# A change to a kernel

A Trainium2 kernel in Tile for eight cores. Each change is traced through the code before it is run; then its result is given, and at the end why.

## The inputs

From the reference program:

~~~python
kernel_name = 'mk_sandwich_d1_jaxref_r8_5f4898'
~~~

The reference program's inputs, by name, type and shape, before any split over the cores:

~~~text
L0_attn_hidden_states: bfloat16 [8, 256, 256]
L0_attn_in_proj_w: bfloat16 [10304, 256]
L0_attn_conv_w: bfloat16 [6144, 4]
L0_attn_conv_b: bfloat16 [6144]
L0_attn_dt_bias: bfloat16 [64]
L0_attn_A_log: bfloat16 [64]
L0_attn_D: bfloat16 [64]
L0_attn_norm_w: bfloat16 [4096]
L0_attn_out_proj_w: bfloat16 [256, 4096]
L0_ffn_gate_w: bfloat16 [8, 256]
L0_ffn_expert_fc1: bfloat16 [8, 176, 256]
L0_ffn_expert_fc2: bfloat16 [8, 176, 256]
L0_ffn_expert_proj: bfloat16 [8, 256, 176]
L0_ffn_shared_fc1: bfloat16 [704, 256]
L0_ffn_shared_fc2: bfloat16 [704, 256]
L0_ffn_shared_proj: bfloat16 [256, 704]
L0_ffn_shared_gate_w: bfloat16 [1, 256]
~~~

## The kernel

This version passes the check below.

~~~python
import concourse.bass as bass
import concourse.tile as tile
from concourse import mybir
from concourse.masks import make_identity
from concourse.kernels.custom_comms.mesh import (
    tile_mesh_allgather_device,
    tile_mesh_alltoall_device,
)
ACT = mybir.ActivationFunctionType
ALU = mybir.AluOpType
BF = mybir.dt.bfloat16
F32 = mybir.dt.float32
ALL = ("core_a", "core_b", "hbm")
GROUPS = [list(range(8))]
EPS = 1e-5
NB, L, HID = 8, 256, 256
H_LOC, P_HD = 8, 64
CH = H_LOC * P_HD
NPH = 4
BPP = NB // NPH
F_E, F_S = 176, 88
NCH = 17
def input_shard_spec():
    return {
        "L0_attn_dt_bias": (ALL,),
        "L0_attn_A_log": (ALL,),
        "L0_attn_D": (ALL,),
        "L0_attn_norm_w": (ALL,),
        "L0_attn_out_proj_w": (None, ALL),
        "L0_ffn_expert_fc1": (ALL, None, None),
        "L0_ffn_expert_fc2": (ALL, None, None),
        "L0_ffn_expert_proj": (None, ALL, None),
        "L0_ffn_shared_fc1": (ALL, None),
        "L0_ffn_shared_fc2": (ALL, None),
        "L0_ffn_shared_proj": (ALL, None),
    }
def flo(a):
    return min(a * 128, 2112 - 128)
def bc(ap, axis, n):
    a = ap.unsqueeze(axis)
    shape = list(a.shape)
    shape[axis] = n
    return a.to_broadcast(shape)
class Kernel:
    def __init__(self, tc, ins, outs):
        self.tc, self.nc = tc, tc.nc
        self.i = {k.replace("L0_attn_", "").replace("L0_ffn_", ""): v for k, v in ins.items()}
        self.out = outs[0]
    def loads(self):
        nc, i, c = self.nc, self.i, self.cp
        pid = nc.partition_id()
        x = i["hidden_states"]
        self.xin = [c.tile([128, 4, HID], BF, name=f"xin{p}") for p in range(NPH)]
        def load_x(p, eng):
            eng.dma_start(
                out=self.xin[p][:],
                in_=x[BPP * p : BPP * (p + 1)].rearrange("b (j p) c -> p (b j) c", p=128),
            )
        w, cw, cb = i["in_proj_w"], i["conv_w"], i["conv_b"]
        self.wnat = c.tile([128, 10, HID], BF, name="wnat")
        self.wdt_nat = c.tile([8, HID], BF, name="wdt_nat")
        self.cw = c.tile([128, 6, 4], BF, name="cw")
        self.small = c.tile([128, 3, 8], BF, name="small_in")
        load_x(0, nc.sync)
        load_x(1, nc.sync)
        nc.scalar.dma_start(
            out=self.wnat[:, 8:10, :],
            in_=w[8192:10240, :].rearrange("(n r) c -> r n c", n=2)[bass.ds(pid * 128, 128)],
        )
        nc.sync.dma_start(
            out=self.wnat[:, 0:4, :],
            in_=w[bass.ds(4096 + pid * 512, 512), :].rearrange("(a p) c -> p a c", p=128),
        )
        nc.scalar.dma_start(
            out=self.cw[:, 4:6, :],
            in_=cw[4096:6144, :].rearrange("(n r) k -> r n k", n=2)[bass.ds(pid * 128, 128)],
        )
        nc.scalar.dma_start(
            out=self.cw[:, 0:4, :],
            in_=cw[bass.ds(pid * 512, 512), :].rearrange("(a p) k -> p a k", p=128),
        )
        nc.sync.dma_start(out=self.wdt_nat[:], in_=w[bass.ds(10240 + pid * 8, 8), :])
        for n, key in enumerate(("dt_bias", "A_log", "D")):
            nc.scalar.dma_start(out=self.small[:, n, :], in_=i[key][:].partition_broadcast(128))
        nc.sync.dma_start(out=self.brow[0:1, 0:CH], in_=cb[bass.ds(pid * 512, 512)].unsqueeze(0))
        nc.sync.dma_start(
            out=self.brow[0:1, CH : CH + 256].rearrange("o (n r) -> o n r", n=2),
            in_=cb[4096:6144].rearrange("(n r) -> n r", n=2)[:, bass.ds(pid * 128, 128)].unsqueeze(0),
        )
        nc.sync.dma_start(
            out=self.wnat[:, 4:8, :],
            in_=w[bass.ds(pid * 512, 512), :].rearrange("(a p) c -> p a c", p=128),
        )
        for p in range(2, NPH):
            load_x(p, nc.sync)
        self.wo_nat = c.tile([128, 2, CH], BF, name="wo_nat")
        nc.sync.dma_start(
            out=self.wo_nat[:], in_=i["out_proj_w"].rearrange("(a p) c -> p a c", p=128)
        )
        self.nw_in = c.tile([128, 4], BF, name="nw_in")
        nc.sync.dma_start(out=self.nw_in[:], in_=i["norm_w"][:].rearrange("(a p) -> p a", p=128))
        self.fcn = self.work.tile([88, 2, 3, HID], BF, name="rx", bufs=3)
        for w_, (e, s) in enumerate((("expert_fc1", "shared_fc1"), ("expert_fc2", "shared_fc2"))):
            nc.sync.dma_start(
                out=self.fcn[:, w_, 0:2, :], in_=i[e][0].rearrange("(a p) c -> p a c", p=88)
            )
            nc.sync.dma_start(out=self.fcn[:, w_, 2, :], in_=i[s][:, :])
        self.prn = self.work.tile([32, 2112], BF, name="f_hh", bufs=2)
        nc.sync.dma_start(
            out=self.prn[:, 0:1408].rearrange("p (e f) -> p e f", e=8),
            in_=i["expert_proj"].rearrange("e c f -> c e f"),
        )
        nc.sync.dma_start(out=self.prn[:, 1408:2112], in_=i["shared_proj"][:, :])
        self.gnat = c.tile([9, HID], BF, name="gnat")
        nc.sync.dma_start(out=self.gnat[0:8, :], in_=i["gate_w"][:, :])
        nc.sync.dma_start(out=self.gnat[8:9, :], in_=i["shared_gate_w"][:, :])
        self.xres = c.tile([64, NPH, HID], BF, name="xres")
        xr = x.rearrange("(p n) l c -> n l p c", n=2)
        for n in range(2):
            nc.sync.dma_start(
                out=self.xres[32 * n : 32 * n + 32], in_=xr[n][bass.ds(pid * 32, 32)],
            )
    def consts(self):
        nc, c = self.nc, self.cp
        self.mhalf = c.tile([128, 4], F32, name="mhalf")
        nc.vector.memset(self.mhalf[:], -0.5)
        self.ident = c.tile([128, 128], BF, name="ident")
        make_identity(nc, self.ident[:])
        self.RL = c.tile([128, 8, 3, 4, 32], BF, name="RL")
        nc.gpsimd.memset(self.RL[:], 0.0)
        nc.gpsimd.memset(self.RL[:, :, 0, :, 6:9], 1.0)
        nc.gpsimd.memset(self.RL[:, :, 1, :, 0:3], 1.0)
        nc.gpsimd.memset(self.RL[:, :, 2, :, 3:6], 1.0)
        self.hnT = c.tile([128, 2, NB, L], BF, name="hnT")
        self.brow = c.tile([128, CH + 256], BF, name="brow")
        nc.vector.memset(self.brow[:], 0.0)
        self.orow = c.tile([128, 512], BF, name="orow")
        nc.vector.memset(self.orow[:], 0.0)
        nc.vector.memset(self.orow[0:1, :], 1.0)
        self.xraw = c.tile([128, 4, BPP, 3 + L], BF, name="xraw")
        nc.vector.memset(self.xraw[:, :, :, 0:3], 0.0)
        self.bcraw = c.tile([128, 2, BPP, 3 + L], BF, name="bcraw")
        nc.vector.memset(self.bcraw[:, :, :, 0:3], 0.0)
        lnw = c.tile([128, 1], F32, name="lnw")
        nc.scalar.activation(out=lnw[:], in_=self.mhalf[:, 0:1], func=ACT.Exp)
    def consts2(self):
        nc, c = self.nc, self.cp
        self.tri = c.tile([128, 128], F32, name="tri")
        nc.gpsimd.memset(self.tri[:], 1.0)
        nc.gpsimd.affine_select(
            out=self.tri[:], in_=self.tri[:], compare_op=ALU.is_ge, fill=0.0,
            base=0, pattern=[[1, 128]], channel_multiplier=-1,
        )
        self.ones32 = c.tile([128, 128], F32, name="ones32")
        nc.gpsimd.memset(self.ones32[:], 1.0)
        self.negr = c.tile([128, 4, 128], BF, name="negr")
        nc.gpsimd.memset(self.negr[0:32], 0.0)
        nc.gpsimd.affine_select(
            out=self.negr[0:32], in_=self.negr[0:32], compare_op=ALU.is_ge, fill=-1e30,
            base=0, pattern=[[32, 4], [-1, 128]], channel_multiplier=1,
        )
        for q in range(1, 4):
            nc.vector.tensor_copy(out=self.negr[32 * q : 32 * q + 32], in_=self.negr[0:32])
        self.onesb = c.tile([128, 32], BF, name="onesb")
        nc.gpsimd.memset(self.onesb[:], 1.0)
        self.meancol = c.tile([128, 1], BF, name="meancol")
        nc.gpsimd.memset(self.meancol[:], 1.0 / (32 * 4096))
    def consts3(self):
        nc, c = self.nc, self.cp
        self.sel = c.tile([9, 2112], BF, name="sel")
        nc.gpsimd.memset(self.sel[:], 1.0)
        e = self.sel[:, 0:1408]
        nc.gpsimd.affine_select(
            out=e, in_=e, compare_op=ALU.is_ge, fill=0.0, base=0,
            pattern=[[1, 1408]], channel_multiplier=-F_E,
        )
        nc.gpsimd.affine_select(
            out=e, in_=e, compare_op=ALU.is_gt, fill=0.0, base=F_E,
            pattern=[[-1, 1408]], channel_multiplier=F_E,
        )
        s = self.sel[:, 1408:2112]
        nc.gpsimd.affine_select(
            out=s, in_=s, compare_op=ALU.is_ge, fill=0.0, base=-8,
            pattern=[[0, 704]], channel_multiplier=1,
        )
    def small_consts(self):
        nc, c = self.nc, self.cp
        self.negA = c.tile([128, 8], F32, name="negA")
        ea = c.tile([128, 8], F32, name="ea")
        nc.scalar.activation(out=ea[:], in_=self.small[:, 1, :], func=ACT.Exp)
        nc.vector.tensor_scalar_mul(out=self.negA[:], in0=ea[:], scalar1=-1.0)
        self.dtb = c.tile([128, 8], F32, name="dtb")
        nc.vector.tensor_copy(out=self.dtb[:], in_=self.small[:, 0, :])
    def small_consts2(self):
        nc, c = self.nc, self.cp
        dh = c.tile([128, 8], F32, name="dh")
        nc.vector.tensor_scalar_mul(out=dh[:], in0=self.small[:, 2, :], scalar1=0.5)
        self.DI = c.tile([128, 8, 128], BF, name="DI")
        nc.gpsimd.tensor_tensor(
            out=self.DI[:], in0=bc(self.ident[:], 1, 8), in1=bc(dh[:], 2, 128), op=ALU.mult
        )
        self.nw = c.tile([128, 4], F32, name="nw")
        nc.vector.tensor_scalar_mul(out=self.nw[:], in0=self.nw_in[:], scalar1=0.5)
    def wtrans(self, name, src, n, tag, eng):
        nc = self.nc
        t = self.cp.tile([128, 2, n * 128], BF, name=name)
        ps = self.ps.tile([128, 2, n * 128], BF, name="g", bufs=4)
        for k in range(2):
            for a in range(n):
                nc.tensor.transpose(
                    out=ps[:, k, a * 128 : (a + 1) * 128],
                    in_=self.wnat[:, src + a, k * 128 : (k + 1) * 128], identity=self.ident[:],
                )
        eng(out=t[:], in_=ps[:])
        return t
    def conv_taps(self):
        nc, c = self.nc, self.cp
        self.dg = c.tile([128, 6, 4, 128], BF, name="dg")
        for a in (4, 5, 0, 1, 2, 3):
            (nc.gpsimd if a < 4 else nc.vector).tensor_tensor(
                out=self.dg[:, a], in0=bc(self.ident[:], 1, 4), in1=bc(self.cw[:, a, :], 2, 128), op=ALU.mult
            )
    def dt_weights(self):
        nc, c = self.nc, self.cp
        self.wdt = c.tile([128, 2, 8], BF, name="wdt")
        ps = self.ps.tile([128, 2, 8], BF, name="g", bufs=4)
        for k in range(2):
            nc.tensor.transpose(
                out=ps[:, k, :], in_=self.wdt_nat[:, k * 128 : (k + 1) * 128], identity=self.ident[0:8, 0:8]
            )
        nc.vector.tensor_copy(out=self.wdt[:], in_=ps[:])
    def out_weights(self):
        nc, c = self.nc, self.cp
        self.wo = c.tile([128, 4, HID], BF, name="wo")
        ps = self.ps.tile([128, 4, HID], BF, name="g", bufs=4)
        for ct in range(4):
            for a in range(2):
                nc.tensor.transpose(
                    out=ps[:, ct, a * 128 : (a + 1) * 128],
                    in_=self.wo_nat[:, a, ct * 128 : (ct + 1) * 128], identity=self.ident[:],
                )
        for ct in range(4):
            nc.vector.tensor_scalar(
                out=self.wo[:, ct, :], in0=ps[:, ct, :], scalar1=self.nw[:, ct : ct + 1], scalar2=None,
                op0=ALU.mult,
            )
    def ffn_weights(self):
        tc, nc, c = self.tc, self.nc, self.cp
        mE = c.tile([128, 4, F_E], BF, name="mE")
        mS = c.tile([128, 4, F_S], BF, name="mS")
        for w in range(2):
            ps = self.ps.tile([128, 2, 3, 88], BF, name="g", bufs=4)
            for k in range(2):
                for a in range(3):
                    nc.tensor.transpose(
                        out=ps[:, k, a, :], in_=self.fcn[:, w, a, k * 128 : (k + 1) * 128],
                        identity=self.ident[0:88, 0:88],
                    )
            nc.vector.tensor_copy(
                out=mE[:, 2 * w : 2 * w + 2, :], in_=ps[:, :, 0:2, :].rearrange("p k a f -> p k (a f)")
            )
            nc.scalar.copy(out=mS[:, 2 * w : 2 * w + 2, :], in_=ps[:, :, 2, :])
        mP = c.tile([128, NCH, 32], BF, name="mP")
        ps = self.ps.tile([128, NCH, 32], BF, name="g", bufs=4)
        for a in range(NCH):
            nc.tensor.transpose(
                out=ps[:, a, :], in_=self.prn[:, flo(a) : flo(a) + 128], identity=self.ident[0:32, 0:32]
            )
        nc.vector.memset(mP[0:64, NCH - 1, :], 0.0)
        nc.scalar.copy(out=mP[:, 0 : NCH - 1, :], in_=ps[:, 0 : NCH - 1, :])
        nc.vector.tensor_copy(out=mP[64:128, NCH - 1, :], in_=ps[64:128, NCH - 1, :])
        self.gT = c.tile([128, 2, 9], BF, name="gT")
        ps = self.ps.tile([128, 2, 10], BF, name="g", bufs=4)
        for k in range(2):
            nc.tensor.transpose(
                out=ps[:, k, 0:9], in_=self.gnat[:, k * 128 : (k + 1) * 128], identity=self.ident[0:9, 0:9]
            )
        nc.vector.tensor_copy(out=self.gT[:], in_=ps[:, :, 0:9])
        self.fE = c.tile([128, 4, 8, F_E], BF, name="fE")
        self.fS = c.tile([128, 4, 8, F_S], BF, name="fS")
        self.pr = c.tile([128, 8, NCH * 32], BF, name="pr")
        with tc.collective(
            replica_groups=GROUPS, shared_outs=[self.fE[:], self.fS[:], self.pr[:]], sems=1
        ) as cc:
            (recv,) = cc.sems
            n = 0
            for dst, src, pat in (
                (self.fE, mE[:], "R p w f -> S p w R f"),
                (self.fS, mS[:], "R p w f -> S p w R f"),
                (self.pr, mP[:].rearrange("p a c -> p (a c)"), "R p f -> S p R f"),
            ):
                cc.remote_dma_broadcast_einops(dst[:], src, remote_sem=recv, repeat=pat)
                n += 16
            cc.wait_inc(recv, n, acquire=[self.fE[:], self.fS[:], self.pr[:]])
    def rstd(self, out, var):
        nc = self.nc
        n = out.shape[1]
        t = self.work.tile([out.shape[0], n], F32, name=f"rstd{n}", bufs=4)
        nc.vector.tensor_scalar_add(out=t[:], in0=var, scalar1=EPS)
        nc.gpsimd.tensor_tensor(out=out, in0=t[:], in1=self.mhalf[0 : out.shape[0], 0:n], op=ALU.pow)
    def ln_in(self, p):
        nc, w = self.nc, self.work
        st = w.tile([128, 4, 6], F32, name="st", bufs=2)
        mv = w.tile([128, 4, 2], F32, name="mv", bufs=2)
        rs = w.tile([128, 4], F32, name="rs", bufs=2)
        hn = w.tile([128, 4, HID], BF, name="hn", bufs=2)
        xin = self.xin[p]
        for t in range(4):
            nc.vector.bn_stats(out=st[:, t, :], in_=xin[:, t, :])
        for t in range(4):
            nc.vector.bn_aggr(out=mv[:, t, :], in_=st[:, t, :])
        self.rstd(rs[:], mv[:, :, 1])
        yield
        for t in range(4):
            nc.vector.tensor_scalar(
                out=hn[:, t, :], in0=xin[:, t, :], scalar1=mv[:, t, 0:1], scalar2=rs[:, t : t + 1],
                op0=ALU.subtract, op1=ALU.mult,
            )
        yield
        ps = self.ps.tile([128, 2, 4, 128], BF, name="g", bufs=4)
        for k in range(2):
            for t in range(4):
                nc.tensor.transpose(
                    out=ps[:, k, t, :], in_=hn[:, t, k * 128 : (k + 1) * 128], identity=self.ident[:]
                )
        nc.vector.tensor_copy(
            out=self.hnT[:, :, BPP * p : BPP * (p + 1), :],
            in_=ps[:].rearrange("p k (b j) i -> p k b (j i)", b=BPP),
        )
        yield
    def silu2(self, out, ps):
        nc = self.nc
        th = self.work.tile(list(ps.shape), F32, name="th", bufs=3)
        nc.scalar.activation(out=th[:], in_=ps, func=ACT.Tanh, scale=0.5)
        nc.vector.scalar_tensor_tensor(out=out, in0=th[:], scalar=1.0, in1=ps, op0=ALU.add, op1=ALU.mult)
    def gtile(self, p, shape, early=False):
        if early and p == 0:
            return self.ps.tile(shape, F32, name="d", bufs=4)
        return self.ps.tile(shape, F32, name="g", bufs=4)
    def project(self, p, w, lo, early=False):
        ps = self.gtile(p, [128, BPP, L], early)
        for k in range(2):
            self.nc.tensor.matmul(
                out=ps[:], lhsT=w[:, k, lo : lo + 128], rhs=self.hnT[:, k, BPP * p : BPP * (p + 1), :],
                start=(k == 0), stop=(k == 1),
            )
        return ps
    def stage_bc(self, p):
        nc, w = self.nc, self.work
        bcT = self.P[p]["bcT"] = w.tile([128, 2, BPP, L], BF, name="bcT", bufs=2)
        raw = self.bcraw
        for n in range(2):
            ps = self.project(p, self.wbc, n * 128, True)
            nc.scalar.copy(out=raw[:, n, :, 3 : 3 + L], in_=ps[:])
            yield
        for n in range(2):
            ps = self.gtile(p, [128, BPP, L])
            nc.tensor.matmul(
                out=ps[:].rearrange("p b i -> p (b i)"), lhsT=self.brow[:, CH + n * 128 : CH + (n + 1) * 128],
                rhs=self.orow[:], start=True, stop=False,
            )
            for tap in range(4):
                nc.tensor.matmul(
                    out=ps[:], lhsT=self.dg[:, 4 + n, tap], rhs=raw[:, n, :, tap : tap + L], start=False, stop=(tap == 3)
                )
            self.silu2(bcT[:, n], ps[:])
            yield
    def stage_x(self, p):
        nc, w = self.nc, self.work
        xs = self.P[p]["xs"] = w.tile([128, 2, BPP, CH], BF, name="xs", bufs=2)
        raw = self.xraw
        for ct in range(4):
            ps = self.project(p, self.wx, ct * 128, True)
            (nc.vector.tensor_copy if ct % 2 else nc.scalar.copy)(out=raw[:, ct, :, 3 : 3 + L], in_=ps[:])
            yield
        for b in range(BPP):
            for jt in range(2):
                ps = self.gtile(p, [128, 4, 128])
                nc.tensor.matmul(
                    out=ps[:].rearrange("p a c -> p (a c)"), lhsT=self.orow[:, 0:128], rhs=self.brow[:, 0:CH], start=True, stop=False
                )
                for ct in range(4):
                    for tap in range(4):
                        nc.tensor.matmul(
                            out=ps[:, ct], lhsT=raw[:, ct, b, jt * 128 + tap : jt * 128 + tap + 128],
                            rhs=self.dg[:, ct, tap], start=False, stop=(ct == 3 and tap == 3),
                        )
                self.silu2(xs[:, jt, b, :], ps[:].rearrange("p a c -> p (a c)"))
                yield
    def stage_z(self, p):
        sz = self.P[p]["sz"] = self.work.tile([128, 4, BPP, L], BF, name="sz", bufs=2)
        for ct in range(4):
            ps = self.project(p, self.wz, ct * 128)
            self.silu2(sz[:, ct], ps[:])
            yield
    def dt_pair(self, u):
        nc, c, w = self.nc, self.cp, self.work
        nt = 4 * BPP
        ps = self.ps.tile([128, nt, 8], F32, name="g", bufs=4)
        for n in range(2):
            for jt in range(2):
                for b in range(BPP):
                    t = (n * 2 + jt) * BPP + b
                    for k in range(2):
                        nc.tensor.matmul(
                            out=ps[:, t, :],
                            lhsT=self.hnT[:, k, BPP * (2 * u + n) + b, jt * 128 : jt * 128 + 128],
                            rhs=self.wdt[:, k, :], start=(k == 0), stop=(k == 1),
                        )
        sh = [128, nt, 8]
        v = w.tile(sh, F32, name="dt_v", bufs=1)
        nc.vector.tensor_tensor(out=v[:], in0=ps[:], in1=bc(self.dtb[:], 1, nt), op=ALU.add)
        na = w.tile(sh, F32, name="dt_na", bufs=1)
        nc.vector.scalar_tensor_tensor(out=na[:], in0=v[:], scalar=-1.0, in1=v[:], op0=ALU.mult, op1=ALU.min)
        e = w.tile(sh, F32, name="dt_e", bufs=1)
        nc.scalar.activation(out=e[:], in_=na[:], func=ACT.Exp)
        l = w.tile(sh, F32, name="dt_l", bufs=1)
        nc.scalar.activation(out=l[:], in_=e[:], func=ACT.Ln, bias=1.0)
        dt = w.tile(sh, F32, name="dt", bufs=1)
        nc.vector.scalar_tensor_tensor(out=dt[:], in0=v[:], scalar=0.0, in1=l[:], op0=ALU.max, op1=ALU.add)
        dA = self.dA[u] = c.tile(sh, F32, name=f"dA{u}")
        nc.vector.tensor_tensor(out=dA[:], in0=dt[:], in1=bc(self.negA[:], 1, nt), op=ALU.mult)
        dth = self.dth[u] = c.tile(sh, F32, name=f"dth{u}")
        nc.vector.tensor_scalar_mul(out=dth[:], in0=dt[:], scalar1=0.5)
    def decay(self, p):
        nc, w, P = self.nc, self.work, self.P[p]
        RL = self.RL
        if p % 2 == 0:
            dA5 = self.dA[p // 2][:].rearrange("p (u j b) h -> p u j b h", u=2, j=2)
            cs = self.ps.tile([128, 2, 2, BPP, 8], F32, name="g", bufs=4)
            nc.tensor.matmul(out=cs[:, :, 0], lhsT=self.tri[:], rhs=dA5[:, :, 0], start=True, stop=True)
            nc.tensor.matmul(out=cs[:, :, 1], lhsT=self.tri[:], rhs=dA5[:, :, 1], start=True, stop=False)
            nc.tensor.matmul(out=cs[:, :, 1], lhsT=self.ones32[:], rhs=dA5[:, :, 0], start=False, stop=True)
            Rv = RL[:, :, 0, :, 0:6].rearrange("p t q (s n) -> p t q s n", s=2)
            def part(n):
                return Rv[:, :, :, :, n]
            csv = cs[:].rearrange("p u j b (q s) -> p (u j b) q s", s=2)
            r1 = w.tile([128, 8, 4, 2], F32, name="r1", bufs=1)
            r2 = w.tile([128, 8, 4, 2], F32, name="r2", bufs=1)
            nc.vector.tensor_copy(out=part(0), in_=csv)
            nc.vector.tensor_tensor(out=r1[:], in0=csv, in1=part(0), op=ALU.subtract)
            nc.vector.tensor_copy(out=part(1), in_=r1[:])
            nc.vector.tensor_tensor(out=r2[:], in0=r1[:], in1=part(1), op=ALU.subtract)
            nc.vector.tensor_copy(out=part(2), in_=r2[:])
            for s in range(2):
                nc.vector.tensor_scalar_mul(
                    out=RL[:, :, 1 + s, :, 6:9], in0=RL[:, :, 0, :, 3 * s : 3 * s + 3], scalar1=-1.0
                )
        yield
        RLT = P["RLT"] = w.tile([128, BPP, 3, 2, 128], BF, name="RLT", bufs=2)
        for b in range(BPP):
            pt = self.ps.tile([128, 3, 2, 128], BF, name="g", bufs=4)
            for kind in range(3):
                for jt in range(2):
                    nc.tensor.transpose(
                        out=pt[:, kind, jt, :],
                        in_=RL[:, (p % 2) * 4 + jt * BPP + b, kind].rearrange("p q c -> p (q c)"), identity=self.ident[:],
                    )
            nc.vector.tensor_copy(out=RLT[:, b], in_=pt[:])
            yield
    def mix(self, p):
        nc, w, P = self.nc, self.work, self.P[p]
        bcT = P["bcT"]
        CB = P["CB"] = w.tile([128, BPP, 3, 128], BF, name="cb", bufs=2)
        for b in range(BPP):
            ps = self.ps.tile([128, 3, 128], F32, name="g", bufs=4)
            nc.tensor.matmul(
                out=ps[:, 0:2, :], lhsT=bcT[:, 0, b, 0:128], rhs=bcT[:, 1, b, :], start=True, stop=True
            )
            nc.tensor.matmul(
                out=ps[:, 2, :], lhsT=bcT[:, 0, b, 128:256], rhs=bcT[:, 1, b, 128:256], start=True, stop=True
            )
            nc.scalar.mul(out=CB[:, b], in_=ps[:], mul=0.25)
            yield
        xdt = P["xdt"] = w.tile([128, 2, BPP, CH], BF, name="xdt", bufs=2)
        for b in range(BPP):
            for jt in range(2):
                nc.gpsimd.tensor_tensor(
                    out=xdt[:, jt, b, :].rearrange("p (h e) -> p h e", h=8),
                    in0=P["xs"][:, jt, b, :].rearrange("p (h e) -> p h e", h=8),
                    in1=bc(self.dth[p // 2][:, ((p % 2) * 2 + jt) * BPP + b, :], 2, P_HD), op=ALU.mult,
                )
            yield
    def stage_b(self, p):
        nc, w, P = self.nc, self.work, self.P[p]
        RLT, CB = P["RLT"], P["CB"]
        M1, M0 = [], {}
        d = [self.ps.tile([128, BPP, 2, 128], F32, name="d", bufs=4) for _ in range(4)]
        for b in range(BPP):
            for s in range(2):
                for q in range(4):
                    r = slice(32 * q, 32 * q + 9)
                    nc.tensor.matmul(
                        out=d[q][:, b, s, :], lhsT=RLT[r, b, 1 + s, 1, :], rhs=RLT[r, b, 0, 1, :],
                        start=(b == 0 and s == 0), stop=False,
                    )
        for i in range(4):
            for q in range(4):
                r = slice(32 * q, 32 * q + 32)
                nc.tensor.matmul(
                    out=d[q][:].rearrange("p b s i -> p (b s) i")[:, :, 32 * i : 32 * i + 32],
                    lhsT=self.negr[r, i, :], rhs=bc(self.ident[r, r], 1, 4), start=False, stop=(i == 3),
                )
        for q in range(4):
            e = w.tile([128, BPP, 2, 128], BF, name="E", bufs=4)
            nc.scalar.activation(out=e[:], in_=d[q][:], func=ACT.Exp)
            m = w.tile([128, BPP, 2, 128], BF, name="M1", bufs=4)
            nc.vector.tensor_tensor(out=m[:], in0=e[:], in1=bc(CB[:, :, 2, :], 2, 2), op=ALU.mult)
            M1.append(m)
        yield
        y2 = w.tile([128, 4, BPP, L], BF, name="y2", bufs=1)
        yg = w.tile([128, 4, BPP, L], BF, name="yg", bufs=1)
        def decays(b):
            M0[b] = []
            d = [self.ps.tile([128, 2, L], F32, name="d", bufs=4) for _ in range(4)]
            for s in range(2):
                for q in range(4):
                    r = slice(32 * q, 32 * q + 9)
                    nc.tensor.matmul(
                        out=d[q][:, s, :], lhsT=RLT[r, b, 1 + s, 0, :],
                        rhs=RLT[r, b, 0].rearrange("p j i -> p (j i)"), start=(s == 0), stop=False,
                    )
            for i in range(4):
                for q in range(4):
                    r = slice(32 * q, 32 * q + 32)
                    nc.tensor.matmul(
                        out=d[q][:, :, 32 * i : 32 * i + 32],
                        lhsT=self.negr[r, i, :], rhs=bc(self.ident[r, r], 1, 2), start=False, stop=(i == 3),
                    )
            for q in range(4):
                e = w.tile([128, 2, L], BF, name="E", bufs=4)
                nc.scalar.activation(out=e[:], in_=d[q][:], func=ACT.Exp)
                m = w.tile([128, 2, L], BF, name="M0", bufs=8)
                nc.vector.tensor_tensor(
                    out=m[:], in0=e[:], in1=bc(CB[:, b, 0:2, :].rearrange("p j i -> p (j i)"), 1, 2), op=ALU.mult
                )
                M0[b].append(m)
        def outputs(b, cp):
            xs, xdt, sz = P["xs"], P["xdt"], P["sz"]
            yp = self.ps.tile([128, 2, L], F32, name="g", bufs=4)
            for cc in range(2):
                ct = 2 * cp + cc
                for n in range(4):
                    for s in range(2):
                        h = 2 * ct + s
                        hc = slice(h * P_HD, (h + 1) * P_HD)
                        o = yp[64 * s : 64 * s + 64, cc, :]
                        if n == 0:
                            nc.tensor.matmul(out=o, lhsT=xdt[:, 0, b, hc], rhs=M0[b][ct][:, s, :], start=True, stop=False)
                        elif n == 1:
                            nc.tensor.matmul(out=o[:, 128:256], lhsT=xdt[:, 1, b, hc], rhs=M1[ct][:, b, s, :], start=False, stop=False)
                        else:
                            jt = n - 2
                            nc.tensor.matmul(
                                out=o[:, jt * 128 : jt * 128 + 128], lhsT=xs[:, jt, b, hc], rhs=self.DI[:, h, :],
                                start=False, stop=(jt == 1),
                            )
            nc.scalar.activation(out=y2[:, 2 * cp : 2 * cp + 2, b, :], in_=yp[:], func=ACT.Square)
            nc.vector.tensor_tensor(
                out=yg[:, 2 * cp : 2 * cp + 2, b, :], in0=yp[:], in1=sz[:, 2 * cp : 2 * cp + 2, b, :], op=ALU.mult
            )
        for b in range(BPP):
            decays(b)
            yield
        for b in range(BPP):
            for cp in range(2):
                outputs(b, cp)
                yield
        pay = w.tile([128, 8, 3, BPP, 32], BF, name="pay", bufs=1)
        for c in range(3):
            ps = self.ps.tile([128, BPP, L], F32, name="g", bufs=4)
            for ct in range(4):
                if c < 2:
                    nc.tensor.matmul(
                        out=ps[:], lhsT=self.wo[:, ct, c * 128 : (c + 1) * 128], rhs=yg[:, ct], start=(ct == 0), stop=(ct == 3)
                    )
                else:
                    nc.tensor.matmul(
                        out=ps[32 * ct : 32 * ct + 32], lhsT=self.onesb[:], rhs=y2[:, ct], start=True, stop=True
                    )
            dst = pay[:, :, c].rearrange("p r b t -> p b r t")
            src = ps[:].rearrange("p b (r t) -> p b r t", t=32)
            if c == 0 and p + 1 < NPH:
                nc.vector.tensor_copy(out=dst, in_=src)
            else:
                nc.scalar.copy(out=dst, in_=src)
            yield
        rx = P["rx"] = self.work.tile([128, 8, 3 * BPP * 32], BF, name="rx", bufs=3)
        tile_mesh_alltoall_device(
            self.tc, rx[:], pay[:].rearrange("p r c b t -> p r (c b t)"), replica_groups=GROUPS
        )
    def ffn(self, phases):
        nc, w = self.nc, self.work
        T = 64 * len(phases)
        ps = self.ps.tile([T, HID + 1], F32, name="g", bufs=4)
        for n, p in enumerate(phases):
            v = self.P[p]["rx"][:].rearrange("p s (c t) -> p s c t", c=3)
            tp = slice(64 * n, 64 * n + 64)
            for c in range(3):
                for s in range(8):
                    o = ps[tp, c * 128 : (c + 1) * 128] if c < 2 else ps[tp, 256:257]
                    nc.tensor.matmul(
                        out=o, lhsT=v[:, s, c, :], rhs=self.ident[:] if c < 2 else self.meancol[:],
                        start=(s == 0), stop=(s == 7),
                    )
            if n + 1 < len(phases):
                yield
        st = w.tile([T, 6], F32, name="f_st", bufs=2)
        mv = w.tile([T, 2], F32, name="f_mv", bufs=2)
        ve = w.tile([T, 1], F32, name="f_ve", bufs=2)
        nc.vector.bn_stats(out=st[:], in_=ps[:, 0:HID])
        nc.vector.tensor_scalar(
            out=ve[:], in0=ps[:, 256:257], scalar1=EPS, scalar2=EPS, op0=ALU.add, op1=ALU.mult
        )
        nc.vector.bn_aggr(out=mv[:], in_=st[:])
        ra = w.tile([T, 1], F32, name="f_ra", bufs=2)
        nc.vector.tensor_tensor(out=ve[:], in0=ve[:], in1=mv[:, 1:2], op=ALU.add)
        nc.gpsimd.tensor_tensor(out=ra[:], in0=ve[:], in1=self.mhalf[0:T, 0:1], op=ALU.pow)
        x1 = w.tile([T, HID], F32, name="x1", bufs=2)
        for n, p in enumerate(phases):
            tp = slice(64 * n, 64 * n + 64)
            nc.vector.scalar_tensor_tensor(
                out=x1[tp], in0=ps[tp, 0:HID], scalar=ra[tp], in1=self.xres[:, p], op0=ALU.mult, op1=ALU.add
            )
        st2 = w.tile([T, 6], F32, name="f_st", bufs=2)
        mv2 = w.tile([T, 2], F32, name="f_mv", bufs=2)
        nc.vector.bn_stats(out=st2[:], in_=x1[:])
        nc.vector.bn_aggr(out=mv2[:], in_=st2[:])
        r2 = w.tile([T, 1], F32, name="f_r2", bufs=2)
        self.rstd(r2[:], mv2[:, 1:2])
        xc = w.tile([T, HID], F32, name="f_y", bufs=1)
        nc.vector.tensor_scalar(out=xc[:], in0=x1[:], scalar1=mv2[:, 0:1], scalar2=None, op0=ALU.subtract)
        hn = w.tile([T, HID], BF, name="f_hn", bufs=2)
        nc.vector.tensor_scalar(out=hn[:], in0=xc[:], scalar1=r2[:], scalar2=None, op0=ALU.mult)
        mr = w.tile([T, 1], F32, name="f_mr", bufs=2)
        nc.vector.tensor_tensor(out=mr[:], in0=mv[:, 0:1], in1=ra[:], op=ALU.mult)
        nc.vector.tensor_scalar(out=x1[:], in0=x1[:], scalar1=mr[:], scalar2=None, op0=ALU.subtract)
        yield
        pt = self.ps.tile([128, 2, T], BF, name="g", bufs=4)
        for k in range(2):
            nc.tensor.transpose(out=pt[:, k, :], in_=hn[:, k * 128 : (k + 1) * 128], identity=self.ident[0:T, 0:T])
        hT = w.tile([128, 2, T], BF, name="f_hT", bufs=2)
        nc.vector.tensor_copy(out=hT[:], in_=pt[:])
        yield
        pl = self.ps.tile([T, 9], F32, name="g", bufs=4)
        for k in range(2):
            nc.tensor.matmul(out=pl[:], lhsT=hT[:, k, :], rhs=self.gT[:, k, :], start=(k == 0), stop=(k == 1))
        lg = w.tile([T, 9], F32, name="f_lg", bufs=2)
        nc.vector.tensor_copy(out=lg[:], in_=pl[:])
        top = w.tile([T, 8], F32, name="f_top", bufs=2)
        nc.vector.max(out=top[:], in_=lg[:, 0:8])
        nmx = w.tile([T, 1], F32, name="f_nmx", bufs=2)
        nc.vector.tensor_scalar_mul(out=nmx[:], in0=top[:, 0:1], scalar1=-1.0)
        pe = w.tile([T, 9], F32, name="f_pe", bufs=2)
        sm = w.tile([T, 1], F32, name="f_sm", bufs=2)
        nc.scalar.activation(out=pe[:, 0:8], in_=lg[:, 0:8], func=ACT.Exp, bias=nmx[:], accum_out=sm[:])
        nc.scalar.activation(out=pe[:, 8:9], in_=lg[:, 8:9], func=ACT.Exp, scale=-1.0)
        rc = w.tile([T, 2], F32, name="f_rc", bufs=2)
        nc.vector.tensor_copy(out=rc[:, 0:1], in_=sm[:])
        nc.vector.tensor_scalar_add(out=rc[:, 1:2], in0=pe[:, 8:9], scalar1=1.0)
        nc.vector.reciprocal(out=rc[:], in_=rc[:])
        cm = w.tile([T, 9], BF, name="f_cm", bufs=2)
        keep = w.tile([T, 8], F32, name="f_keep", bufs=2)
        nc.vector.tensor_scalar(
            out=keep[:], in0=lg[:, 0:8], scalar1=top[:, 1:2], scalar2=rc[:, 0:1], op0=ALU.is_ge, op1=ALU.mult
        )
        nc.vector.tensor_tensor(out=cm[:, 0:8], in0=keep[:], in1=pe[:, 0:8], op=ALU.mult)
        nc.vector.tensor_copy(out=cm[:, 8:9], in_=rc[:, 1:2])
        yield
        if phases[0] == 0:
            hh = self.cp.tile([128, NCH, T], BF, name="wnat")
        else:
            hh = w.tile([128, NCH, T], BF, name="f_hh", bufs=2)
        cT = w.tile([9, T], BF, name="f_cT", bufs=2)
        G = 512 // T
        sizes = (4, 4, 3, 3, 3) if T == 128 else (6, 6, 5)
        groups = [(sum(sizes[:m]), n) for m, n in enumerate(sizes)]
        def fcw(wk, a):
            f0 = flo(a)
            if f0 < 1408:
                return self.fE[:, wk].rearrange("p r f -> p (r f)")[:, f0 : f0 + 128]
            return self.fS[:, wk].rearrange("p r f -> p (r f)")[:, f0 - 1408 : f0 - 1408 + 128]
        for m, (g0, ng) in enumerate(groups):
            pn = "g" if phases[0] == 0 and m < 2 else "d"
            p1 = self.ps.tile([128, G, T], F32, name=pn, bufs=4)
            p2 = self.ps.tile([128, G, T], F32, name=pn, bufs=4)
            for which, pp in ((0, p1), (1, p2)):
                for a in range(ng):
                    for k in range(2):
                        nc.tensor.matmul(
                            out=pp[:, a, :], lhsT=fcw(2 * which + k, g0 + a), rhs=hT[:, k, :],
                            start=(k == 0), stop=(k == 1),
                        )
            th = w.tile([128, G, T], F32, name="th", bufs=3)
            u = w.tile([128, G, T], BF, name="f_u", bufs=3)
            nc.scalar.activation(out=th[:, 0:ng], in_=p1[:, 0:ng], func=ACT.Tanh, scale=0.5)
            nc.vector.scalar_tensor_tensor(
                out=u[:, 0:ng], in0=th[:, 0:ng], scalar=1.0, in1=p1[:, 0:ng], op0=ALU.add, op1=ALU.mult
            )
            src = p2
            if m % 2:
                src = w.tile([128, G, T], BF, name="f_u", bufs=3)
                nc.scalar.copy(out=src[:, 0:ng], in_=p2[:, 0:ng])
            nc.vector.tensor_tensor(out=hh[:, g0 : g0 + ng], in0=src[:, 0:ng], in1=u[:, 0:ng], op=ALU.mult)
            yield
            if m == (1 if phases[0] == 0 else len(groups) - 1):
                pc = self.ps.tile([9, T], BF, name="g", bufs=4)
                nc.tensor.transpose(out=pc[:], in_=cm[:], identity=self.ident[0:T, 0:T])
                nc.vector.tensor_copy(out=cT[:], in_=pc[:])
        for g0, ng in groups:
            p3 = self.ps.tile([128, G, T], F32, name="g", bufs=4)
            for a in range(ng):
                nc.tensor.matmul(
                    out=p3[:, a, :], lhsT=self.sel[:, flo(g0 + a) : flo(g0 + a) + 128], rhs=cT[:],
                    start=True, stop=True,
                )
            cb = w.tile([128, G, T], BF, name="f_u", bufs=3)
            nc.scalar.mul(out=cb[:, 0:ng], in_=p3[:, 0:ng], mul=0.5)
            v = hh[:, g0 : g0 + ng]
            nc.vector.tensor_tensor(out=v, in0=v, in1=cb[:, 0:ng], op=ALU.mult)
            yield
        po = self.ps.tile([T, HID], F32, name="g", bufs=4)
        prv = self.pr[:].rearrange("p r (a c) -> p r a c", a=NCH)
        for a in range(NCH):
            nc.tensor.matmul(
                out=po[:].rearrange("p (r c) -> p r c", r=8), lhsT=hh[:, a, :], rhs=prv[:, :, a, :],
                start=(a == 0), stop=(a == NCH - 1),
            )
        st3 = w.tile([T, 6], F32, name="f_st", bufs=2)
        mv3 = w.tile([T, 2], F32, name="f_mv", bufs=2)
        nc.vector.bn_stats(out=st3[:], in_=po[:])
        nc.vector.bn_aggr(out=mv3[:], in_=st3[:])
        r3 = w.tile([T, 1], F32, name="f_r3", bufs=2)
        self.rstd(r3[:], mv3[:, 1:2])
        y = w.tile([T, HID], F32, name="f_y", bufs=1)
        nc.vector.tensor_scalar(out=y[:], in0=po[:], scalar1=mv3[:, 0:1], scalar2=None, op0=ALU.subtract)
        yo = w.tile([T, HID], BF, name="f_yo", bufs=2)
        nc.vector.scalar_tensor_tensor(
            out=yo[:], in0=y[:], scalar=r3[:], in1=x1[:], op0=ALU.mult, op1=ALU.add
        )
        ev = self.work.tile([T, 8, HID], BF, name="every", bufs=2)
        tile_mesh_allgather_device(self.tc, ev[:], yo[:], "R p f -> S p R f", replica_groups=GROUPS)
        for k in range(2 * len(phases)):
            (nc.scalar if k % 2 and phases[0] == NPH - 1 else nc.sync).dma_start(
                out=self.out[2 * phases[0] + k].rearrange("(r t) c -> t r c", t=32),
                in_=ev[k * 32 : (k + 1) * 32],
            )
    def run(self):
        tc = self.tc
        with tc.tile_pool(name="const", bufs=1) as self.cp, tc.tile_pool(name="work", bufs=2) as self.work, \
                tc.tile_pool(name="ps", bufs=1, space=bass.MemoryType.PSUM) as self.ps, \
                tc.manual_schedule(engines={mybir.EngineType.PE, mybir.EngineType.Pool}):
            self.P = [{} for _ in range(NPH)]
            nc = self.nc
            self.dA, self.dth = {}, {}
            none = iter(())
            et = mybir.EngineType
            PRE = {et.DVE, et.SP, et.Activation}
            with tc.manual_schedule(engines=PRE):
                self.consts()
                self.loads()
                L0, L1 = self.ln_in(0), self.ln_in(1)
                self.wbc = self.wtrans("wbc", 8, 2, "g", nc.scalar.copy)
                next(L0)
                next(L1)
                self.dt_weights()
                self.wx = self.wtrans("wx", 0, 4, "g", nc.scalar.copy)
                next(L0)
                next(L0)
                next(L1)
                next(L1)
                self.conv_taps()
                bc0, x0, z0 = self.stage_bc(0), self.stage_x(0), self.stage_z(0)
                next(bc0)
                next(bc0)
                self.small_consts()
                self.dt_pair(0)
                for _ in range(4):
                    next(x0)
                self.consts2()
                d0, m0 = self.decay(0), self.mix(0)
                next(bc0)
                next(d0)
                next(bc0)
                self.small_consts2()
                next(x0)
                next(d0)
                next(d0)
                next(m0)
                next(m0)
                self.wz = self.wtrans("wz", 4, 4, "g", nc.scalar.copy)
                next(x0)
                next(m0)
            self.out_weights()
            for p in range(NPH):
                B = self.stage_b(p)
                C = X = Z = D = M = F = G = S = T = none
                if p + 1 < NPH:
                    C, X, Z = self.stage_bc(p + 1), self.stage_x(p + 1), self.stage_z(p + 1)
                    D, M = self.decay(p + 1), self.mix(p + 1)
                plan = "B C C X X B X X C C B D X Z B X Z B D X Z B D X Z B M M B B B M M"
                if p == 0:
                    S, T = self.ln_in(2), self.ln_in(3)
                    plan = (
                        "B x x C C B z z S T B m z z B X X B X X S T B C C B S T X Z D X Z D D B X Z B X Z M M B M M"
                    )
                if p == 1:
                    self.consts3()
                    plan = "B W C C X X B X X C C B t B B B B X Z D X Z D X Z D X Z M M B B B M M"
                if p == 2:
                    fa, fb, fc = self.ffn((0, 1)), self.ffn((2,)), self.ffn((3,))
                    F = fa
                    plan = "B C C X X B X X C C B F D X Z B F X Z B D X Z B F D X Z B M M B F B B M M"
                if p == 3:
                    F, G = fa, fb
                    plan = "B F B F B F G B F B F B G F B F B G F B F F B F B"
                gens = {"B": B, "C": C, "X": X, "Z": Z, "D": D, "M": M, "F": F, "G": G, "S": S, "T": T}
                gens.update({"x": x0, "z": z0, "m": m0})
                for step in plan.split():
                    if step == "W":
                        self.ffn_weights()
                    elif step == "t":
                        self.dt_pair(1)
                    else:
                        next(gens[step], None)
                for n in "CXZDMBST":
                    for _ in gens[n]:
                        pass
            for step in "G G G G G G H G H H H H H H H H H H".split():
                next({"G": G, "H": fc}[step], None)
            for g in (F, G, fc):
                for _ in g:
                    pass
def kernel(tc: tile.TileContext, ins: dict, outs: list) -> None:
    Kernel(tc, ins, outs).run()
~~~

## The check

Each version is built for the chip and then run in the instruction-level simulator with its race detector on. The run must end, and the outputs must be finite and agree with the reference within bounds. A version can fail by a data race, a semaphore race, a deadlock, NaN or inf, wrong values, a read of memory that it has not written, or a refusal by the build. The simulator fills memory that was never written with NaN and refuses most reads of bytes that still belong to an earlier tile. Tile gives a tile its slot at its first write; tiles of one tag take their slots in the order in which the code first writes them, while other ready work may be reordered; a deadlock over slots is found when the kernel is built. The race detector takes semaphore waits and drains, with what follows from them, as order. Queue order serves between TensorE's matmuls and transposes, except in the row-tile case below; on another engine it does not order a compute instruction's write after an earlier compute instruction's read, whatever the distance. It also counts as data races, when nothing orders them, two engines on one PSUM bank and 32-partition quadrant, reads included; two matmuls from different row tiles of one tiling mode into one bank and quadrant; and two Pool instructions in which different Q7 cores both read or both write the same 16 partitions, the cores being counted from each operand's start partition. A wait on an engine's compute instruction covers its earlier compute instructions. Most reads of SBUF or PSUM bytes last written under another tensor's name are refused, padding included.

## Change 1, to the kernel above

~~~diff
--- before.py
+++ after.py
@@ -580,7 +580,7 @@
                     )
             dst = pay[:, :, c].rearrange("p r b t -> p b r t")
             src = ps[:].rearrange("p b (r t) -> p b r t", t=32)
-            if c == 0 and p + 1 < NPH:
+            if c == (0 if p + 1 < NPH else 1):
                 nc.vector.tensor_copy(out=dst, in_=src)
             else:
                 nc.scalar.copy(out=dst, in_=src)
@@ -813,7 +813,7 @@
                     plan = "B C C X X B X X C C B F D X Z B F X Z B D X Z B F D X Z B M M B F B B M M"
                 if p == 3:
                     F, G = fa, fb
-                    plan = "B F B F B F G B F B F B G F B F B G F B F F B F B"
+                    plan = "B F B F B F G B F B F B G B G B B B"
                 gens = {"B": B, "C": C, "X": X, "Z": Z, "D": D, "M": M, "F": F, "G": G, "S": S, "T": T}
                 gens.update({"x": x0, "z": z0, "m": m0})
                 for step in plan.split():
@@ -826,8 +826,8 @@
                 for n in "CXZDMBST":
                     for _ in gens[n]:
                         pass
-            for step in "G G G G G G H G H H H H H H H H H H".split():
-                next({"G": G, "H": fc}[step], None)
+            for step in "F F F F F G H F G G H G G G H H H H H G H H H H H H H H".split():
+                next({"F": F, "G": G, "H": fc}[step], None)
             for g in (F, G, fc):
                 for _ in g:
                     pass
~~~

### Trace

1. The diff, hunk by hunk.
 - Hunk 1, `stage_b`: in phase 3 the evacuation of `c == 1` moves from ScalarE to VectorE; it touches `ps` (tag "g") and `pay`.
 - Hunk 2, the phase 3 plan: fewer F steps and one fewer B; touches the interleaving of `stage_b`, `fa`, `fb`.
 - Hunk 3, the tail: F steps added, H (`fc`) begun earlier; touches `ffn` tags, among them "g", "d", `x1`, `f_y`, `f_st`, `f_hh`, `f_u`.

2. Hunk 1. With p = 3, `c == (0 if p + 1 < NPH else 1)` picks c = 1 for `nc.vector.tensor_copy(out=dst, in_=src)`; c = 0 and 2 stay on `nc.scalar.copy`. For p = 0..2 the choice is still c = 0. The operands are an fp32 PSUM source and a bf16 SBUF output, with one tensor input. The Trainium skill's PSUM page lets VectorE read PSUM, and each c has its own "g" tile and its own slice of `pay`. This change closes.

3. Hunk 2, does a B step go missing? `stage_b` yields once after M1, twice in `decays`, four times in `outputs` and three times in the `c` loop: 10 yields, 11 segments. The new plan has 10 B. The eleventh segment, with `tile_mesh_alltoall_device`, runs in `for n in "CXZDMBST"`, so `P[3]["rx"]` exists before the tail starts. Closed.

4. Segments of `fa`, phases (0, 1), T = 128: 1 first half of matmuls; 2 second half and norms; 3 transpose; 4 gate; 5–9 five `fcw` groups; 10–14 five `p3` groups; 15 `po` and the output. `fb` and `fc`, T = 64, have 10: 1 matmuls and norms, 2 transpose, 3 gate, 4–6 groups, 7–9 `p3`, 10 output.

5. Running the steps. The phase 2 plan holds four F: `fa` 1–4. The new phase 3 plan holds five F, so `fa` reaches 9, and three G, so `fb` reaches 3. In the tail "F F F F F" runs `fa` 10–14, "G" runs `fb` 4, "H" runs `fc` 1, and only the following "F" runs `fa` 15. The former order finished all 15 `fa` segments inside phase 3 (4 + 11), before any H.

6. Does `fc` 1 need something that `fa` 15 frees? `x1 = w.tile([T, HID], F32, name="x1", bufs=2)` is allocated in the norm segment of each `ffn`. First writes come in the order `fa`, `fb`, `fc`. With two slots, the third must take a slot released by `fa` or `fb`. The last reader of `fa`'s is in segment 15: `out=yo[:], in0=y[:], scalar=r3[:], in1=x1[:]`. `fb`'s lives until its segment 10, later still. So `fc`'s x1 write waits for `fa`'s `yo`.

7. Could VectorE reordering simply run `fa`'s `yo` first? `yo` needs `r3`, from `self.rstd(r3[:], mv3[:, 1:2])`, whose last instruction is `nc.gpsimd.tensor_tensor(... op=ALU.pow)`. Pool is under `tc.manual_schedule(engines={mybir.EngineType.PE, mybir.EngineType.Pool})`, so it keeps code order. In `fc` 1, `self.rstd(r2[:], mv2[:, 1:2])` puts its own pow ahead of that one. That pow needs `mv2`, from `st2`, from `fc`'s `x1`. The cycle is: `fc` x1 → `fa` yo → `fa` r3 pow → `fc` r2 pow → `fc` x1.

8. A second cycle does not rest on Pool order. `f_y` has `bufs=1`: `xc` in `fc` 1 is first written before `y` in `fa` 15 by the order within a tag. `y` waits for `xc` to be released; `xc` reads `fc`'s `x1`; that waits for `yo`, which reads `y`. The same loop closes again.

9. Is there an escape through PSUM order? `fc` 1's "g" tile and `fa` 15's `po` occupy different slots of four, so `po` can be computed; neither cycle uses `po`'s slot. Other places: `fa`'s `hh` sits in tag "wnat", and `f_hh` with two slots serves `prn`, `fb` and `fc`, `prn` being done in phase 1. Those tags do not stall.

10. Weighing: the VectorE evacuation and the missing B step are sound. The early H demands a third `x1` while both earlier ones are live, and their release depends on work behind it in Pool order and in the `f_y` tag. No schedule avoids this, and the build's slot search should meet it before any simulation. The forecast is a deadlock.

Verdict before the run: it deadlocks (chance of passing: 3 in 100).

### Result

The version deadlocked.

~~~text
concourse.bass_interp.DeadlockException: Deadlock detected!
Tile x1_2639 (needed by I-2640, InstTensorScalarPtr from kernel.py::622) is waiting for a slot of tag 'x1' (without tag= or offset=, a tile's tag is its name) of pool 'work' (bufs=2); all of that tag's slots are held by x1_1861, x1_2349.
If the tiles on a line above must be live at the same time, raise bufs= for their tag or give some of them another tag.
Core 0, ins I-2643, InstBNStats from kernel.py::627 deadlocked waiting for instruction I-2640, InstTensorScalarPtr from kernel.py::622 to complete in instruction I-2643
Core 0, ins I-2644, InstBNStatsAggregate from kernel.py::628 deadlocked waiting for instruction I-2643, InstBNStats from kernel.py::627 to complete in instruction I-2644
Core 0, ins I-2647, InstTensorScalarPtr from kernel.py::299 deadlocked waiting for instruction I-2644, InstBNStatsAggregate from kernel.py::628 to complete in instruction I-2647
Core 0, ins I-2648, InstTensorTensor from kernel.py::300 deadlocked waiting for instruction I-2647, InstTensorScalarPtr from kernel.py::299 to complete in instruction I-2648
Core 0, ins I-2650, InstTensorScalarPtr from kernel.py::632 deadlocked waiting for instruction I-2644, InstBNStatsAggregate from kernel.py::628 to complete in instruction I-2650
Core 0, ins I-2650, InstTensorScalarPtr from kernel.py::632 deadlocked waiting for instruction I-2640, InstTensorScalarPtr from kernel.py::622 to complete in instruction I-2650
Core 0, ins I-2652, InstTensorScalarPtr from kernel.py::634 deadlocked waiting for instruction I-2650, InstTensorScalarPtr from kernel.py::632 to complete in instruction I-2652
Core 0, ins I-2652, InstTensorScalarPtr from kernel.py::634 deadlocked waiting for instruction I-2648, InstTensorTensor from kernel.py::300 to complete in instruction I-2652
Core 0, ins I-2655, InstTensorScalarPtr from kernel.py::637 deadlocked waiting for instruction I-2650, InstTensorScalarPtr from kernel.py::632 to complete in instruction I-2655
[cut]
~~~

## Trying a fix

Step 6, with steps 7 and 8 closing the loops: `x1_2639` is `fc`'s, needed by I-2640; `x1_1861` is `fa`'s and `x1_2349` `fb`'s. The tail's seventh step, H, must follow the next F, which also puts `fa`'s `y` and last pow first; raising `x1` alone leaves `f_y` closed.

~~~diff
--- before.py
+++ after.py
@@ -827,5 +827,5 @@
                     for _ in gens[n]:
                         pass
-            for step in "F F F F F G H F G G H G G G H H H H H G H H H H H H H H".split():
+            for step in "F F F F F G F H G G H G G G H H H H H G H H H H H H H H".split():
                 next({"F": F, "G": G, "H": fc}[step], None)
             for g in (F, G, fc):
~~~

`fa` 15 now precedes `fc` 1, so `yo` frees the first `x1` slot and only `fb` and `fc` hold one afterwards. The `f_y` order becomes `fa` y, `fc` xc, `fb` y, `fc` y, with each predecessor releasable. The two slots of `f_hT`, `f_cT` and `f_hh` also suffice. No bytes are added. The remaining risk is a hidden race in the new phase 3 order or around the collectives; it looks small. Chance of passing: 90 in 100.

The patched version passed the check.

The pass confirms that `fa` 15 ahead of the first H closes the fault; the patched version was not run on a chip. It removes the cycle and gives up placing `fc` 1 ahead of `fa` 15 in the code. The try's "raising `x1` alone leaves `f_y` closed" is false: that loop also needs `fc`'s `x1` to wait for `yo`, so a third `x1` slot opens both. No run tested hunk 1 alone.

## Why change 1 failed

The deciding rule, stated by the message, is that a tile waits for a free slot of its tag, here "x1" with `bufs=2`. Both loops pass through that wait: without it `fc`'s `xc` could be written and released, and `fa`'s `y` could follow in `f_y`. In the passing kernel `fa` finished the last of its 15 segments inside phase 3, before the first H, so its slot was freed by work already ahead in code order.

On a chip. The build stops while the instructions are being ordered, so no program exists and nothing reaches a chip.

The trace in hindsight. Steps 6 and 7 decided it: three `x1` tiles over two slots, with the release behind Pool's code order. Step 8's loop has a different middle but hangs on the same `x1` wait.

Recounted: `stage_b` has 10 yields and 11 segments; `fa` has 15, of which 4 run in phase 2, 5 in phase 3 and 5 before the first H of the failing tail; `fb` and `fc` have 10.

The printed part of the message shows neither `fa`'s `r3` `pow` waiting behind `fc`'s nor the `f_y` loop; the first rests on Pool's code order, the second on the first-write order within a tag. The patched version keeps hunk 1's VectorE copy and the missing B step, and its pass settles for the check that neither does damage there.

To carry over. When a change starts another interleaved generator before an earlier one ends, count the live tiles of each tag against `bufs`, and check whether the read that frees a slot waits on work that comes after the new generator's, either on an engine kept in code order or in the first-write order of another tag.
